# A change to a kernel

A Trainium2 kernel in Tile. Each change is traced through the code before it is run; then its result is given, and at the end why.

## The inputs

From the reference program:

~~~python
kernel_name = 'mk_adaln_d1_jaxref_r4_076eb0'
~~~

The reference program's inputs, by name, type and shape:

~~~text
L0_attn_hidden_states: float32 [2, 1024, 1024]
L0_attn_Wqkv: float32 [3072, 1024]
L0_attn_q_ln_w: float32 [1024]
L0_attn_q_ln_b: float32 [1024]
L0_attn_k_ln_w: float32 [1024]
L0_attn_k_ln_b: float32 [1024]
L0_attn_Wout: float32 [1024, 1024]
L0_ffn_Wg: float32 [2752, 1024]
L0_ffn_Wu: float32 [2752, 1024]
L0_ffn_Wd: float32 [1024, 2752]
L0_ffn_ag: float32 [2752]
L0_ffn_au: float32 [2752]
L0_ffn_ad: float32 [1024]
L0_c: float32 [2, 1024]
L0_wmod: float32 [1024, 6144]
~~~

## The kernel

This version passes the check below. Parts that the changes do not touch are left out, as marked.

~~~python
import itertools
from contextlib import ExitStack
import numpy as np
import concourse.bass as bass
import concourse.tile as tile
from concourse import mybir
from concourse.bass import ds, ts
from concourse.masks import make_identity
from concourse._compat import with_exitstack
FP = mybir.dt.float32
AF = mybir.ActivationFunctionType
ALU = mybir.AluOpType
PSUM = bass.MemoryType.PSUM
DRAM = bass.MemoryType.DRAM
P = 128
H = 32
HD = 32
CLIP = 8.0
EPS = 1e-5
# ... lines 20 to 50 left out
):
    nc = tc.nc
    B, S, D = x.shape
    INTER = wg_t.shape[1]
    KC = D // P
    NT = S // P
    NIC = (INTER + P - 1) // P
    NMOD = wmod.shape[1] // D
    HALF = D // 2
    const = ctx.enter_context(tc.tile_pool(name="const", bufs=1))
    dram = ctx.enter_context(tc.tile_pool(name="dram", bufs=1, space=DRAM))
    x1_dram = [
        dram.tile([P, D], FP, tag=f"x1_{t}", name=f"x1_{t}") for t in range(B * NT)
# ... lines 64 to 66 left out
    ones = const.tile([P, P], FP, name="ones")
    nc.gpsimd.memset(ones, 1.0)
    eps_t = const.tile([P, 1], FP, name="eps_t")
# ... lines 70 to 88 left out
    vt = const.tile([P, NR], FP, name="vt")
    modt = const.tile([P, NMOD, KC, B], FP, name="modt")
    with tc.tile_pool(name="prep", bufs=1) as prep, tc.tile_pool(
        name="wmod", bufs=4
    ) as wmp, tc.tile_pool(name="prep_ps", bufs=6, space=PSUM) as pps, tc.tile_pool(
        name="prep_tp", bufs=1, space=PSUM
    ) as ptp:
        rows = prep.tile([P, P], FP, name="rows")
# ... lines 97 to 101 left out
        rest = INTER - full * P
# ... lines 103 to 160 left out
    def normalize(dst, t, small, nm):
        st = small.tile([P, 2, 6], FP, tag="st", name=f"st_{nm}")
        for j in range(2):
            nc.vector.bn_stats(st[:, j, :], t[:, ts(j, HALF)])
        mv = small.tile([P, 2], FP, tag="mv", name=f"mv_{nm}")
        nc.vector.bn_aggr(mv, st)
        sd = small.tile([P, 1], FP, tag="sd", name=f"sd_{nm}")
        nc.scalar.activation(sd, mv[:, 1:2], AF.Sqrt, bias=eps_t)
        rstd = small.tile([P, 1], FP, tag="rstd", name=f"rstd_{nm}")
        nc.vector.reciprocal(rstd, sd)
        nc.vector.tensor_scalar(dst, t, mv[:, 0:1], rstd, ALU.subtract, ALU.mult)
# ... lines 172 to 182 left out
    with tc.tile_pool(name="qkv", bufs=1) as qkvp:
        for b in range(B):
# ... lines 185 to 187 left out
            with tc.tile_pool(name="hT", bufs=1) as hp, tc.tile_pool(
                name="wq", bufs=12
            ) as wqp, tc.tile_pool(name="xin", bufs=2) as xp, tc.tile_pool(
                name="raw", bufs=2
            ) as rawp, tc.tile_pool(name="qsmall", bufs=4) as sm, tc.tile_pool(
                name="mm_ps", bufs=2, space=PSUM
            ) as mmp, tc.tile_pool(name="tp_ps", bufs=4, space=PSUM) as tpp:
                hT = hp.tile([P, KC, S], FP, tag="hT", name=f"hT_{b}")
                for t in range(NT):
                    xt = xp.tile([P, D], FP, tag="xt", name=f"xt_{b}_{t}")
# ... lines 198 to 243 left out
            with tc.tile_pool(name="wo", bufs=1) as wop, tc.tile_pool(
                name="att", bufs=3
            ) as ap_, tc.tile_pool(name="tok", bufs=2) as tkp, tc.tile_pool(
                name="asmall", bufs=4
            ) as sm, tc.tile_pool(name="sc_ps", bufs=2, space=PSUM) as scp, tc.tile_pool(
                name="pt_ps", bufs=2, space=PSUM
            ) as ptp, tc.tile_pool(name="av_ps", bufs=2, space=PSUM) as avp:
# ... lines 251 to 259 left out
                        sums = sm.tile([P, H], FP, tag="sums", name=f"sums_{b}_{qt}")
# ... lines 261 to 286 left out
                def turned(qt, h, p):
                    pT = ap_.tile([P, NT, P], FP, tag="pT", name=f"pT_{b}_{qt}_{h}")
                    for g in range(0, qt + 1, 4):
                        n = min(4, qt + 1 - g)
                        tp = ptp.tile([P, 4, P], FP, tag="tp", name=f"pt_{b}_{qt}_{h}_{g}")
                        for j in range(n):
                            nc.tensor.transpose(tp[:, j, :], p[:, ts(g + j, P)], ident)
                        if (g // 4 + h) % 2 == 0:
                            nc.vector.tensor_copy(pT[:, g : g + n, :], tp[:, 0:n, :])
                        else:
                            nc.scalar.copy(pT[:, g : g + n, :], tp[:, 0:n, :])
                    return pT
# ... lines 299 to 335 left out
                units = [(qt, h) for qt in range(NT) for h in range(H)]
# ... lines 337 to 351 left out
    with tc.tile_pool(name="ffn", bufs=1) as fp, tc.tile_pool(name="fsmall", bufs=3) as sm:
# ... lines 353 to 355 left out
        with tc.tile_pool(name="xn", bufs=2) as xp, tc.tile_pool(
            name="tp2_ps", bufs=4, space=PSUM
        ) as tpp, tc.tile_pool(name="gb_ps", bufs=1, space=PSUM) as gbp:
# ... lines 359 to 361 left out
            for t in range(B * NT):
                b = t // NT
                nc.sync.dma_start(x2[t], x1_dram[t])
                xn = xp.tile([P, D], FP, tag="xn", name=f"xn_{t}")
# ... lines 366 to 374 left out
        with tc.tile_pool(name="wgu", bufs=2) as wp, tc.tile_pool(
            name="wd", bufs=2
        ) as wdp, tc.tile_pool(name="act", bufs=3) as acp, tc.tile_pool(
            name="gu_ps", bufs=2, space=PSUM
        ) as gup, tc.tile_pool(name="dn_ps", bufs=4, space=PSUM) as dnp:
# ... lines 380 to 391 left out
            for i in range(NIC):
# ... lines 393 to 408 left out
                for tb in range(B * S // 512):
# ... lines 410 to 417 left out
                    sg = acp.tile([P, 512], FP, tag="sg", name=f"sg_{i}_{tb}")
# ... lines 419 to 450 left out
):
    nc = tc.nc
    B, S, D = x.shape
    INTER = wg_t.shape[1]
    KC = D // P
    NT = S // P
    NIC = (INTER + P - 1) // P
    NMOD = wmod.shape[1] // D
    HALF = D // 2
    QB = 512
    flag = ctx.enter_context(tc.tile_pool(name="flag", bufs=1))
    bad_i = flag.tile([1, 1], mybir.dt.int32, name="bad_i")
    work = ctx.enter_context(ExitStack())
    const = work.enter_context(tc.tile_pool(name="const", bufs=1))
    dram = ctx.enter_context(tc.tile_pool(name="dram", bufs=1, space=DRAM))
    x1_dram = [
        dram.tile([P, D], FP, tag=f"x1_{t}", name=f"x1_{t}") for t in range(B * NT)
    ]
    hop_dram = [
        [dram.tile([P, 7, KC // 2, P], FP, tag=f"hop_{b}_{j}", name=f"hop_{b}_{j}") for j in range(NT // 2)]
        for b in range(B)
    ]
    qk_dram = [
        [dram.tile([P, KC, S], FP, tag=f"qk_{b}_{r}", name=f"qk_{b}_{r}") for r in range(2)]
        for b in range(B)
    ]
    v_dram = [dram.tile([P, NT, D], FP, tag=f"v_{b}", name=f"v_{b}") for b in range(B)]
    ao_dram = [
# ... lines 479 to 484 stand in the diff
            for b in range(B)
        ]
        for n in ("sum", "rec")
    )
    NSB = INTER // (4 * P)
    REST = [(r, min(P, INTER - r)) for r in range(NSB * 4 * P, INTER, P)]
    assert len(REST) == 2 and REST[0][1] == P and REST[1][1] <= 64 and B == 2
    NJ = NT // 2
    h2_dram = [
        [dram.tile([P, KC, 2, P], FP, tag=f"h2_{b}_{j}", name=f"h2_{b}_{j}") for j in range(NJ)]
        for b in range(B)
    ]
    bop_dram = {
        o: dram.tile([P, 7, NJ, 2, P], FP, tag=f"bop_{o}", name=f"bop_{o}") for o in OUTER
    }
    wd_dram = {
        o: dram.tile([P, NSB, 2, HALF], FP, tag=f"wdop_{o}", name=f"wdop_{o}")
        for o in ("T1", "T2", "T3", "T4")
    }
    AOUT = ("A11", "A12", "S2", "S1", "S3", "S4", "A22")
    act_dram = {
        q: dram.tile([P, NSB, 2, 2, HALF], FP, tag=f"act_{q}", name=f"act_{q}") for q in AOUT
    }
    rest_dram = [
        dram.tile([P, B, NJ, 2, P], FP, tag=f"actr_{r}", name=f"actr_{r}") for r in range(2)
# ... lines 510 to 512 left out
    ones = const.tile([P, P], FP, name="ones")
    nc.gpsimd.memset(ones, 1.0)
    eps_t = const.tile([P, 1], FP, name="eps_t")
    nc.gpsimd.memset(eps_t, EPS)
    kw = const.tile([P, NT, H], FP, name="kw")
    with tc.tile_pool(name="kwp", bufs=1) as kwp:
        for span, e, h0, h1 in ((128, 7, 0, 4), (256, 6, 4, 8), (QB, 4, 8, H)):
# ... lines 520 to 531 left out
    R_QW = B * KC
    R_QB, R_KW, R_KB, R_AD = R_QW + KC, R_QW + 2 * KC, R_QW + 3 * KC, R_QW + 4 * KC
    R_AG = R_AD + KC
    R_AU = R_AG + NIC
    NR = R_AU + NIC
    vt = const.tile([P, NR], FP, name="vt")
    modt = const.tile([P, NMOD, KC, B], FP, name="modt")
# ... lines 539 to 579 left out
    early = ctx.enter_context(ExitStack())
    qpools = [
        early.enter_context(tc.tile_pool(name=n, bufs=k))
        for n, k in (("a", 2), ("w", 1), ("raw", 4), ("part", 1), ("qs", 1), ("xin", 2), ("qsmall", 2))
    ]
    with tc.tile_pool(name="prep", bufs=1) as prep, tc.tile_pool(
        name="wmod", bufs=2 * KC
    ) as wmp, tc.tile_pool(name="prep_ps", bufs=1, space=PSUM) as pps:
# ... lines 588 to 598 left out
        )
        mps = pps.tile([P, 512], FP, name="mps")
        for k in range(KC):
            for n in range(2):
                mod_product(mps, wms[k][n], k, 2 * n)
        mtp = pps.tile([P, 4, P], FP, name="mtp")
        mod_vectors(0, mps, prep, mtp)
        rows = prep.tile([P, P], FP, name="rows")
        nc.vector.memset(rows, 0.0)
        for r, v in ((R_QW, q_ln_w), (R_QB, q_ln_b), (R_KW, k_ln_w), (R_KB, k_ln_b), (R_AD, ad)):
            nc.scalar.dma_start(rows[r : r + KC, :], v.rearrange("(k p) -> k p", p=P))
        full = INTER // P
        rest = INTER - full * P
        for r, v, at in ((R_AG, ag, 0), (R_AU, au, 64)):
            nc.scalar.dma_start(
                rows[r : r + full, :], v[0 : full * P].rearrange("(k p) -> k p", p=P)
            )
            if rest:
                nc.scalar.dma_start(
                    rows[r + full : r + full + 1, at : at + rest], v[full * P : INTER].rearrange("(o p) -> o p", o=1)
                )
        vps = pps.tile([P, P], FP, name="vps")
        nc.tensor.transpose(vps, rows, ident)
        nc.vector.tensor_copy(vt, vps[:, 0:NR])
        nc.vector.tensor_scalar_mul(vt[:, R_QW : R_QB + KC], vt[:, R_QW : R_QB + KC], SCALE)
    def spread(dst, m, b, small, psum_tile, ks=None):
        for j, k in enumerate(range(KC) if ks is None else ks):
            dg = small.tile([P, P], FP, tag="dg", name=f"dg_{m}_{b}_{k}")
            nc.vector.tensor_scalar_mul(dg, ident, modt[:, m, k, b : b + 1])
            tc.keep_in_program_order(
# ... lines 629 to 635 stand in the diff
            st = small.tile([P, 2, 6], FP, tag=f"st{m}", name=f"st_{nm}_{m}")
# ... lines 637 to 656 stand in the diff
            self.at, self.nt = 0, 0
        def pair(self):
            self.at ^= 1
            return self.b[self.at], self.b[1 - self.at]
        def turn(self):
            self.nt = (self.nt + 1) % (len(self.b) - 2)
            return self.b[2 + self.nt]
    SEVEN = (
        ("x", "A11", "B11", "P1"), ("y", "A12", "B21", "P2"), ("x", "S2", "T2", "U2"),
        ("y", "S1", "T1", "P5"), ("x", "S3", "T3", "U3"), ("y", "S4", "B22", "P53"),
        ("x", "A22", "T4", "U6"),
# ... lines 668 to 670 left out
    SLOT = {q: i for i, q in enumerate(("A11", "A12", "S3", "A22", "S1", "S2", "S4"))}
    def sums_a(a, e0, e1):
        v = {q: a[:, i] for q, i in SLOT.items()}
        e0.tensor_add(v["S1"], v["S3"], v["A22"])
# ... lines 675 to 695 stand in the diff
            first = q in ("P1", "P2", "P5")
            for j in range(KC // 2):
                matmul(
# ... lines 699 to 714 stand in the diff
    def column(t, r):
        return lambda k: t[:, r + k : r + k + 1]
    class Todo:
        def __init__(self, banks):
            self.banks, self.list = banks, []
        def add(self, go):
            self.list.append(go)
        def run(self, n):
            for _ in range(min(n, len(self.list))):
                self.list.pop(0)(self.banks.turn())
                yield TURN
        def places(self, q0, n):
            order = [q for _, _, _, q in SEVEN]
            def between(q):
# ... lines 729 to 779 stand in the diff
                part_t = {}
                def read(q, bank):
                    if q in ("P1", "U2", "P5"):
                        part_t[q] = partp.tile([P, 512], FP, tag=q, name=f"{q}_{b}_{part}_{j}")
                        nc.scalar.copy(part_t[q], bank)
                        return
                    m, n = QUAD[q]
                    dst = raws[m][:, ts(n, HALF)]
                    if q == "U6":
                        nc.vector.tensor_scalar(dst, bank, CLIP, -CLIP, ALU.min, ALU.max)
# ... lines 790 to 809 stand in the diff
                                    qk_dram[b][part][:, :, ds(2 * j * P, 2 * P)],
                                    qs.rearrange("p k m t -> p k (m t)"),
                                )
                        todo.add(go)
    def behind(ins, first):
        tc.add_manual_dep(
            ins.ins, first.ins.name,
# ... lines 817 to 819 left out
    settled = set()
    def attention(b, pools, adder, banks):
        chp, prp, rsp, scp, avp = pools
        groups = [(qb, k) for qb in range(S // QB) for k in range(KC)]
        units = [(qb, k, jb) for qb, k in groups for jb in range(4 * qb + 4)]
        chunks = {}
        acc = {}
        def chunk(i):
            if i < len(groups) and i not in chunks:
# ... lines 829 to 832 left out
                vc = chp.tile([P, NT, P], FP, tag="cv", name=f"cv_{b}_{i}")
# ... lines 834 to 837 left out
        def scores(qb, k, jb):
# ... lines 839 to 845 left out
            for half in (1, 0):
# ... lines 847 to 851 left out
                for g in range(2):
                    r0 = (2 * half + g) * HD
                    ins = matmul(
# ... lines 855 to 878 left out
        def weigh(qb, k, jb, ps):
# ... lines 880 to 883 left out
            if jb == 0:
                acc[0] = avp.tile([P, QB], FP, tag="av", name=f"av_{b}_{k}_{qb}")
                acc[1] = ps
            vs = chunks[qb * KC + k][2][:, jb, :]
            for g in range(4):
                matmul(
                    acc[0][ts(g, HD), ds(off, n)], vs[:, ts(g, HD)], ps[g // 2][:, g % 2, 0:n],
                    start=(jb == 0), stop=(jb == last),
                )
            if jb == last:
                ao = rsp.tile([P, QB], FP, tag="ao", name=f"aot_{b}_{k}_{qb}")
                nc.scalar.copy(ao, acc[0])
                nc.sync.dma_start(ao_dram[b][qb][:, k, :], ao)
            if jb:
                for half in range(2):
                    dst = acc[1][half][:, :, ds(off, n)]
                    adder(half, jb).tensor_add(dst, dst, ps[half][:, :, 0:n])
        def settle(qb, k):
            sm = banks.turn()
            for g in range(4):
                matmul(
                    sm[ts(g, HD), :], ones[:, 0:HD], acc[1][g // 2][:, g % 2, :], start=True, stop=True
                )
            rs = rsp.tile([P, QB], FP, tag="rs", name=f"rs_{b}_{k}_{qb}")
            nc.vector.tensor_copy(rs, sm)
            nc.sync.dma_start(
                sum_dram[b][qb][4 * k : 4 * k + 4, :], rs.rearrange("(g r) q -> g r q", g=4)[:, 0, :]
            )
            if k == KC - 1:
                reciprocals(qb)
        def reciprocals(qb):
# ... lines 915 to 917 left out
            nc.vector.reciprocal(rc, rc)
# ... lines 919 to 921 left out
            settled.add((b, qb))
        def width(u):
            qb, k, jb = u
            return (qb + 1) * QB - max(qb * QB, jb * P)
        def us(u):
            return (0.2 + width(u) / 512) * SLOW.get(u[1], 1.0)
# ... lines 928 to 934 stand in the diff
            if due and due[0][0] == i:
                settle(*due.pop(0)[1:])
                yield 1.2
            if i >= LAG and queue:
# ... lines 939 to 945 stand in the diff
        a = d = 0.0
        live = True
        for us in itertools.chain([0.0], att):
            a += us
            while live and d / dense_us < a / att_us + lead:
                us = next(dense, -1.0)
                if us is None:
                    break
                live = us >= 0.0
                d += us
        for _ in dense:
            pass
    def alone(dense):
        for _ in dense:
            pass
    def inner_b(o, block, j, pool, eng):
        v = block.rearrange("p (q c) h t -> p q c h t", q=2)
        b11, b12, b21, b22 = v[:, 0, :, 0], v[:, 0, :, 1], v[:, 1, :, 0], v[:, 1, :, 1]
        t_ = pool.tile([P, 4, 2, P], FP, tag="inner", name=f"inner_{o}_{j}", bufs=2)
        eng.tensor_sub(t_[:, 0], b12, b11)
        eng.tensor_sub(t_[:, 1], b22, t_[:, 0])
        eng.tensor_sub(t_[:, 2], b22, b12)
        eng.tensor_sub(t_[:, 3], b21, t_[:, 1])
        to = bop_dram[o]
        for r, src_ in ((0, b11), (1, b21), (2, b22)):
            nc.sync.dma_start(to[:, r, j], src_)
        nc.sync.dma_start(to[:, 3:7, j], t_)
    def down_weights(s, pool):
        w = pool.tile([P, 4, D], FP, tag="wdr", name=f"wdr_{s}")
        nc.sync.dma_start(w, wd_t[ds(s * 4 * P, 4 * P), :].rearrange("(j p) e -> p j e", p=P))
        B11, B12, B21, B22 = (
            w[:, 2 * kh : 2 * kh + 2, ts(n, HALF)] for kh, n in ((0, 0), (0, 1), (1, 0), (1, 1))
        )
        ot = pool.tile([P, 4, 2, HALF], FP, tag="wdo", name=f"wdo_{s}")
        nc.vector.tensor_sub(ot[:, 0], B12, B11)
        nc.vector.tensor_sub(ot[:, 1], B22, ot[:, 0])
        nc.vector.tensor_sub(ot[:, 2], B22, B12)
        nc.vector.tensor_sub(ot[:, 3], B21, ot[:, 1])
        for r, o in enumerate(("T1", "T2", "T3", "T4")):
            nc.sync.dma_start(wd_dram[o][:, s], ot[:, r])
    def down_operand(o, l, c):
        if o in wd_dram:
            return wd_dram[o][:, :, l, ts(c, 256)]
# ... lines 989 to 995 stand in the diff
        ga = gap_.tile([P, D], FP, tag="ga", name=f"ga_{b}_{js[0]}")
# ... lines 997 to 1003 stand in the diff
            for g in range(4):
                nc.sync.dma_start(
                    rb[ts(g, HD)],
                    rec_dram[b][qb].rearrange("(k g) q -> g k q", g=4)[g][:, ds(y0, 2 * P)].partition_broadcast(HD),
                )
            a = {
                q: ap_.tile(
                    [P, KC // 2, P], FP, tag=q, name=f"ao{q}_{b}_{j}",
                    bufs=2 if q in ("A21", "A22") else None,
                )
                for q in ("A11", "A12", "A21", "A22", "S1", "S2", "S4")
            }
            for m, kh, q, eng in (
                (1, 1, "A22", nc.vector), (1, 0, "A21", nc.gpsimd), (0, 0, "A11", nc.vector), (0, 1, "A12", nc.gpsimd),
            ):
                nc.sync.dma_start(a[q], ao_dram[b][qb][:, ds(kh * 4, 4), ds(y0 + m * P, P)])
                eng.tensor_mul(a[q], a[q], rb[:, ds(kh * 4, 4), ts(m, P)])
            nc.vector.tensor_add(a["S1"], a["A21"], a["A22"])
            nc.vector.tensor_sub(a["S2"], a["S1"], a["A11"])
            a["S3"] = a["A21"]
            nc.gpsimd.tensor_sub(a["S3"], a["A11"], a["A21"])
            nc.gpsimd.tensor_sub(a["S4"], a["A12"], a["S2"])
            return a
        for j in js:
            while (b, 2 * j * P // QB) not in settled:
                yield None
            qts = (2 * j, 2 * j + 1)
            a = operand(j)
            xs = []
            for m in range(2):
                xr = tkp.tile([P, D], FP, tag="xr", name=f"xr_{b}_{qts[m]}")
                nc.sync.dma_start(xr, x[b, ts(qts[m], P), :])
                xs.append(xr)
            part_t = {}
            def read(q, bank):
                if q in ("P1", "U2", "P5"):
                    part_t[q] = partp.tile([P, 512], FP, tag=q, name=f"o{q}_{b}_{j}")
                    nc.scalar.copy(part_t[q], bank)
# ... lines 1042 to 1044 left out
                if q == "U6":
                    nc.vector.tensor_mul(yg, ga[:, ts(n, HALF)], bank)
                else:
                    nc.vector.tensor_add(yg, part_t[MATE[q]], bank)
# ... lines 1049 to 1087 stand in the diff
        nc.vector.tensor_sub(t1, lo1, t1)
        nc.vector.tensor_sub(t2, hi1, t1)
        nc.gpsimd.tensor_sub(t3, hi1, lo1)
        nc.gpsimd.tensor_sub(t4, t4, t2)
        for o, v, eng in (
            ("T2", t2, nc.vector), ("T1", t1, nc.vector), ("T3", t3, nc.gpsimd),
            ("B22", hi1, nc.vector), ("T4", t4, nc.gpsimd),
        ):
            inner_b(o, v, j, inner_pool, eng)
    ATT_US, QKV_US, OUT_US, REST_US = 218.0, 365.0, 123.0, 62.0
    def halves(half, jb):
        return (nc.vector, nc.gpsimd)[half]
    def mostly(half, jb):
        return nc.gpsimd if half and jb % 2 else nc.vector
    def rest_weights(pool):
        w = [pool.tile([P, KC, P], FP, name=f"restw{r}") for r in range(3)]
        (r0, n0), (r1, n1) = REST
        nc.gpsimd.memset(w[2], 0.0)
        for dst, src_, r, n in (
            (w[0], wg_t, r0, n0), (w[1], wu_t, r0, n0),
            (w[2][:, :, 0:n1], wg_t, r1, n1), (w[2][:, :, 64 : 64 + n1], wu_t, r1, n1),
# ... lines 1109 to 1120 stand in the diff
                for k in range(KC):
# ... lines 1122 to 1129 stand in the diff
            )
            nc.vector.scalar_tensor_tensor(
                ac[:, 0], ps[1], vt[:, R_AU + ib : R_AU + ib + 1], sg[:, 0], ALU.mult, ALU.mult
            )
            nc.vector.scalar_tensor_tensor(
                ac[64 : 64 + n1, 1], ps[2][64 : 64 + n1],
                vt[64 : 64 + n1, R_AU + ib + 1 : R_AU + ib + 2], sg[64 : 64 + n1, 1], ALU.mult, ALU.mult,
            )
            nc.sync.dma_start(rest_dram[0][:, b, j], ac[:, 0].rearrange("p (h t) -> p h t", h=2))
# ... lines 1139 to 1149 stand in the diff
                AHEAD = 5
                loaded = [mod_load(wmr, nc.sync, *pieces[i]) for i in range(AHEAD)]
                def late(todo, part, j):
                    per = -(-len(pieces) // NT)
                    first = ((part - 1) * (NT // 2) + j) * per
                    for i in range(first, min(first + per, len(pieces))):
                        def go(bank, i=i):
                            g, k, n0 = pieces[i]
                            if i + AHEAD < len(pieces):
# ... lines 1159 to 1168 stand in the diff
                att.enter_context(tc.tile_pool(name=n, bufs=k, side="right"))
                for n, k in (("chunk", 2), ("prob", 6), ("rs", 1))
            ] + [
# ... lines 1172 to 1180 stand in the diff
                st.enter_context(tc.tile_pool(name=n, bufs=k))
                for n, k in (("oga", 1), ("ao", 1), ("tok", 4), ("opart", 1))
            ]
# ... lines 1184 to 1214 stand in the diff
        nc.vector.tensor_scalar(least_r, least_r, RS_MIN, None, ALU.is_ge)
        nc.vector.tensor_mul(most, most, least_r)
        nc.vector.tensor_reduce(low, most, mybir.AxisListType.X, ALU.min)
        lows = fps.tile([1, P], FP, name="lows")
# ... lines 1219 to 1224 left out
    STAGES = (
        ("A11", "B11", None, "X"), ("A12", "B21", "X", "C"), ("S2", "T2", "X", "X"),
        ("S1", "T1", None, "Z"), ("S3", "T3", "X", "X"), ("S4", "B22", "T", "T"),
        ("A22", "T4", "X", "X"),
    )
    CHAIN = tuple((c_, qa, qb_, q) for c_, qa, qb_, q in SEVEN)
    def merge(q, bank, to, frm, part_t, pool, nm):
        if q in ("P1", "U2", "P5"):
            m, n = {"P1": (0, 0), "U2": (0, 1), "P5": (1, 1)}[q]
            part_t[q] = pool.tile(list(bank.shape), FP, tag=f"{nm[0]}{q}", name=f"{nm}_{q}")
            if frm is None:
                nc.scalar.copy(part_t[q], bank)
# ... lines 1237 to 1246 left out
    with tc.tile_pool(name="ff_ps", bufs=8, space=PSUM) as fps:
        with tc.tile_pool(name="wab", bufs=1) as wap, tc.tile_pool(name="wlast", bufs=1) as wlp, tc.tile_pool(
            name="bst", bufs=6
        ) as bsp, tc.tile_pool(
            name="wis", bufs=2
        ) as wip, tc.tile_pool(name="res", bufs=1) as rep_, tc.tile_pool(
            name="fpart", bufs=1
        ) as ptp, tc.tile_pool(name="asum", bufs=1) as asp:
            for s in range(NSB):
# ... lines 1256 to 1262 left out
                for mat, w_t in (("g", wg_t), ("u", wu_t)):
                    o = W[mat]
                    o["A22"] = wlp.tile([P, 4, 2, P], FP, tag=f"{mat}A22", name=f"w{mat}A22_{s}")
# ... lines 1266 to 1274 left out
                    nc.gpsimd.tensor_sub(o["S3"], o["A11"], o["S3"])
# ... lines 1276 to 1294 left out
                for n_, (oa, ob, frm, to) in enumerate(STAGES):
                    ins = {}
                    for mat in ("g", "u"):
# ... lines 1298 to 1304 left out
                        ins[mat] = dict(
                            A11=a11, A12=a12, A22=a22, S1=si[:, 0], S2=si[:, 1], S3=si[:, 2], S4=si[:, 3]
                        )
                    bank = {
# ... lines 1309 to 1312 left out
                    part = {"g": {}, "u": {}}
                    tiles = {
                        mat: (None if frm is None else result(mat, frm), result(mat, to)) for mat in ("g", "u")
                    }
                    for c_, qa, qb_, q in CHAIN:
                        bt = bsp.tile([P, NJ, 2, P], FP, tag="bt", name=f"bt_{s}_{n_}_{q}")
                        nc.sync.dma_start(bt, bop_dram[ob][:, INNER.index(qb_)])
                        for mat in ("g", "u"):
                            ps = bank[mat, c_]
# ... lines 1322 to 1327 left out
                            f_, t_ = tiles[mat]
# ... lines 1329 to 1357 left out
        with tc.tile_pool(name="aq", bufs=2) as aqp, tc.tile_pool(name="wdq", bufs=1) as wdp, tc.tile_pool(
            name="wdt", bufs=1
        ) as wtp, tc.tile_pool(
            name="ais", bufs=2
        ) as aip, tc.tile_pool(name="dres", bufs=1) as drp, tc.tile_pool(
            name="dpart", bufs=1
        ) as dpp, tc.tile_pool(name="fin", bufs=3) as fnp, tc.tile_pool(name="fsmall", bufs=2) as sm, tc.tile_pool(
# ... lines 1365 to 1394 left out
                nc.vector.tensor_sub(wt["T1"], wt["B12"], wt["B11"])
                nc.vector.tensor_sub(wt["T2"], wt["B22"], wt["T1"])
                nc.gpsimd.tensor_sub(wt["T3"], wt["B22"], wt["B12"])
                nc.gpsimd.tensor_sub(wt["T4"], wt["B21"], wt["T2"])
# ... lines 1399 to 1474 left out
def kernel(**inputs):
# ... lines 1476 to 1478 left out
    arrays, args = {}, []
    for name, transposed in _INS:
# ... lines 1481 to 1483 left out
        args.append(
            nc.dram_tensor(
# ... lines 1486 to 1494 left out
~~~

## The check

Each version is built for the chip and then run in the instruction-level simulator with its race detector on. The run must end, and the outputs must be finite and agree with the reference within bounds. A version can fail by a data race, a semaphore race, a deadlock, NaN or inf, wrong values, a read of memory that it has not written, or a refusal by the build. The simulator fills memory that was never written with NaN and refuses most reads of bytes that still belong to an earlier tile. Tile gives a tile its slot at its first write; tiles of one tag take their slots in the order in which the code first writes them, while other ready work may be reordered; a deadlock over slots is found when the kernel is built. The race detector takes semaphore waits and drains, with what follows from them, as order. Queue order serves between TensorE's matmuls and transposes, except in the row-tile case below; on another engine it does not order a compute instruction's write after an earlier compute instruction's read, whatever the distance. It also counts as data races, when nothing orders them, two engines on one PSUM bank and 32-partition quadrant, reads included; two matmuls from different row tiles of one tiling mode into one bank and quadrant; and two Pool instructions in which different Q7 cores both read or both write the same 16 partitions, the cores being counted from each operand's start partition. A wait on an engine's compute instruction covers its earlier compute instructions. Most reads of SBUF or PSUM bytes last written under another tensor's name are refused, padding included.

## Change 1, to the kernel above

~~~diff
--- before.py
+++ after.py
@@ -479,6 +479,9 @@
         [dram.tile([P, KC, QB], FP, tag=f"ao_{b}_{qb}", name=f"ao_{b}_{qb}") for qb in range(S // QB)]
         for b in range(B)
     ]
+    wt_dram = [
+        dram.tile([P, 4, KC // 2, HALF], FP, tag=f"wt_{r}", name=f"wt_{r}") for r in range(3)
+    ]
     sum_dram, rec_dram = (
         [
             [dram.tile([H, QB], FP, tag=f"{n}_{b}_{qb}", name=f"{n}_{b}_{qb}") for qb in range(S // QB)]
@@ -629,7 +632,7 @@
                 nc.tensor.matmul(psum_tile[:, ts(j, P)], ones, dg, start=True, stop=True)
             )
         nc.vector.tensor_copy(dst, psum_tile)
-    def normalize(tiles, small, nm):
+    def normalize(tiles, outs, small, nm):
         n = len(tiles)
         mv = small.tile([P, n, 2], FP, tag="mv", name=f"mv_{nm}")
         for m, t in enumerate(tiles):
@@ -637,20 +640,30 @@
             for j in range(2):
                 nc.vector.bn_stats(st[:, j, :], t[:, ts(j, HALF)])
             nc.vector.bn_aggr(mv[:, m, :], st)
-        sd = small.tile([P, n], FP, tag="sd", name=f"sd_{nm}")
-        nc.scalar.activation(sd, mv[:, :, 1], AF.Sqrt, bias=eps_t)
+        ve = small.tile([P, n], FP, tag="ve", name=f"ve_{nm}")
+        nc.vector.tensor_scalar_add(ve, mv[:, :, 1], EPS)
+        lv = small.tile([P, n], FP, tag="lv", name=f"lv_{nm}")
+        nc.scalar.activation(lv, mv[:, :, 1], AF.Ln, bias=eps_t)
         rstd = small.tile([P, n], FP, tag="rstd", name=f"rstd_{nm}")
-        nc.vector.reciprocal(rstd, sd)
-        for m, t in enumerate(tiles):
-            nc.vector.tensor_scalar(t, t, mv[:, m, 0:1], rstd[:, m : m + 1], ALU.subtract, ALU.mult)
-    STEP = 4.0
+        nc.scalar.activation(rstd, lv, AF.Exp, scale=-0.5)
+        fix = small.tile([P, n], FP, tag="fix", name=f"fix_{nm}")
+        nc.vector.tensor_mul(fix, rstd, rstd)
+        nc.vector.tensor_mul(fix, fix, ve)
+        nc.vector.tensor_scalar(fix, fix, -0.5, 1.5, ALU.mult, ALU.add)
+        nc.vector.tensor_mul(rstd, rstd, fix)
+        for m, (t, o) in enumerate(zip(tiles, outs)):
+            nc.vector.tensor_scalar(o, t, mv[:, m, 0:1], rstd[:, m : m + 1], ALU.subtract, ALU.mult)
+    MM = 0.9
     LAG = 2
     SLOW = {0: 1.6, 1: 1.2}
     TURN = 0.6
+    pinned = [False]
+    def in_order(ins):
+        return tc.keep_in_program_order(ins) if pinned[0] else ins
     def matmul(*args, **kw_):
-        return nc.tensor.matmul(*args, **kw_)
+        return in_order(nc.tensor.matmul(*args, **kw_))
     def transpose(*args, **kw_):
-        return nc.tensor.transpose(*args, **kw_)
+        return in_order(nc.tensor.transpose(*args, **kw_))
     class Banks:
         def __init__(self, pool, n, nm):
             self.b = [pool.tile([P, 512], FP, tag=f"bank{i}", name=f"{nm}_bank{i}") for i in range(n)]
@@ -675,21 +688,26 @@
         e0.tensor_sub(v["S2"], v["S1"], v["A11"])
         e1.tensor_sub(v["S3"], v["A11"], v["S3"])
         e1.tensor_sub(v["S4"], v["A12"], v["S2"])
-    def weights_b(pool, w, nm):
+    def weights_b(pool, w, nm, sums=None, made=False):
         bt = {
             q: pool.tile([P, KC // 2, HALF], FP, tag=f"w{q}", name=f"w{q}_{nm}")
             for q in ("B11", "B21", "T3", "B22", "T1", "T2", "T4")
         }
         for q, kh, n in (("B11", 0, 0), ("B21", 1, 0), ("T3", 0, 1), ("B22", 1, 1)):
-            nc.sync.dma_start(
-                bt[q], w[ds(kh * D // 2, D // 2), ds(n * HALF, HALF)].rearrange("(k p) f -> p k f", p=P)
-            )
-        nc.gpsimd.tensor_sub(bt["T1"], bt["T3"], bt["B11"])
-        nc.vector.tensor_sub(bt["T2"], bt["B22"], bt["T1"])
-        nc.gpsimd.tensor_sub(bt["T3"], bt["B22"], bt["T3"])
-        nc.gpsimd.tensor_sub(bt["T4"], bt["B21"], bt["T2"])
+            if q != "T3" or not made:
+                nc.sync.dma_start(
+                    bt[q], w[ds(kh * D // 2, D // 2), ds(n * HALF, HALF)].rearrange("(k p) f -> p k f", p=P)
+                )
+        if not made:
+            nc.gpsimd.tensor_sub(bt["T1"], bt["T3"], bt["B11"])
+            nc.vector.tensor_sub(bt["T2"], bt["B22"], bt["T1"])
+            nc.gpsimd.tensor_sub(bt["T3"], bt["B22"], bt["T3"])
+            nc.gpsimd.tensor_sub(bt["T4"], bt["B21"], bt["T2"])
+        if sums is not None:
+            for r, q in ((2, "T2"), (1, "T1"), (3, "T3"), (0, "T4")):
+                nc.sync.dma_start(*((bt[q], sums[:, r]) if made else (sums[:, r], bt[q])))
         return bt
-    def seven(a, bt, x, y, read, between):
+    def seven(a, bt, x, y, read, between, grain):
         fresh = {"x": True, "y": True}
         for c_, qa, qb_, q in SEVEN:
             bank = x if c_ == "x" else y
@@ -699,16 +717,18 @@
                     bank, a(qa, j), bt[qb_][:, j, :],
                     start=(first and j == 0), stop=(j == KC // 2 - 1), skip_group_check=True,
                 )
+                if j % grain == grain - 1 and j < KC // 2 - 1:
+                    yield grain * MM
             read(q, bank)
-            yield STEP
+            yield grain * MM
             yield from between(q)
-    def turned(tile_, t_bank, dst, mul, add, g):
+    def turned(tile_, t_bank, dst, mul, add, g, shared=True):
         tp = t_bank.rearrange("p (j c) -> p j c", j=4)
         for j in range(4):
             transpose(tp[:, j, :], tile_[:, ts(4 * g + j, P)], ident)
         for j in range(4):
             k = 4 * g + j
-            if j % 2 == 0:
+            if j % 2 == 0 or not shared:
                 nc.vector.tensor_scalar(dst(k), tp[:, j, :], mul(k), add(k), ALU.mult, ALU.add)
             else:
                 nc.scalar.activation(dst(k), tp[:, j, :], AF.Identity, scale=mul(k), bias=add(k))
@@ -729,51 +749,49 @@
                 if order.index(q) >= q0:
                     yield from self.run(n)
             return between
-    def projections(b, pools, banks, late=None, extra=None):
+    def tokens(b, j, todo, ap_, xp, sm):
+        a = ap_.tile([P, 7, KC // 2, P], FP, tag="a", name=f"a_{b}_0_{j}")
+        xs = []
+        for m in range(2):
+            xt = xp.tile([P, D], FP, tag="xt", name=f"xt_{b}_{j}_{m}", bufs=2)
+            nc.scalar.dma_start(xt, x[b, ts(2 * j + m, P), :])
+            xs.append(xt)
+        normalize(xs, xs, sm, f"x{b}_{j}")
+        for m in range(2):
+            for g in range(2):
+                def go(bank, m=m, g=g):
+                    q = (("A11", "A12"), ("S3", "A22"))[m][g]
+                    turned(
+                        xs[m], bank, lambda k: a[:, SLOT[q], k % 4, :],
+                        lambda k: modt[:, 1, k, b : b + 1], lambda k: modt[:, 0, k, b : b + 1], g,
+                    )
+                    if (m, g) == (1, 1):
+                        sums_a(a, nc.vector, nc.gpsimd)
+                        nc.sync.dma_start(hop_dram[b][j], a)
+                todo.add(go)
+        return a
+    def projections(b, pools, banks, places, late=None, extra=None):
         ap_, wp_, rawp, partp, qsp, xp, sm = pools
         todo = Todo(banks)
         made = {}
-        def load_tokens(j):
-            xs = []
-            for m in range(2):
-                xt = xp.tile([P, D], FP, tag="xt", name=f"xt_{b}_{j}_{m}")
-                nc.scalar.dma_start(xt, x[b, ts(2 * j + m, P), :])
-                xs.append(xt)
-            return xs
-        def tokens(j):
-            a = ap_.tile([P, 7, KC // 2, P], FP, tag="a", name=f"a_{b}_0_{j}")
-            xs = load_tokens(j)
-            normalize(xs, sm, f"x{b}_{j}")
-            for m in range(2):
-                for g in range(2):
-                    def go(bank, m=m, g=g):
-                        q = (("A11", "A12"), ("S3", "A22"))[m][g]
-                        turned(
-                            xs[m], bank, lambda k: a[:, SLOT[q], k % 4, :],
-                            lambda k: modt[:, 1, k, b : b + 1], lambda k: modt[:, 0, k, b : b + 1], g,
-                        )
-                        if (m, g) == (1, 1):
-                            sums_a(a, nc.vector, nc.gpsimd)
-                            nc.sync.dma_start(hop_dram[b][j], a)
-                    todo.add(go)
-            made[j] = a
-        tokens(0)
+        if b == 0:
+            made[0] = tokens(b, 0, todo, ap_, xp, sm)
         for part in range(3):
-            bt = weights_b(wp_, wqkv_t[:, ts(part, D)], f"{b}_{part}")
+            bt = weights_b(wp_, wqkv_t[:, ts(part, D)], f"{b}_{part}", wt_dram[part], b > 0)
             for j in range(NT // 2):
                 xb, yb = banks.pair()
-                if part == 0:
+                if b == 0 and part == 0:
                     yield from todo.run(len(todo.list) if j == 0 else 0)
                     a = made.pop(j)
                     if j + 1 < NT // 2:
-                        tokens(j + 1)
+                        made[j + 1] = tokens(b, j + 1, todo, ap_, xp, sm)
                 else:
                     a = ap_.tile([P, 7, KC // 2, P], FP, tag="a", name=f"a_{b}_{part}_{j}")
                     nc.sync.dma_start(a, hop_dram[b][j])
                     if late is not None:
                         late(todo, part, j)
                 if extra is not None:
-                    extra(part * (NT // 2) + j)
+                    extra(todo, part * (NT // 2) + j)
                 raws = [
                     rawp.tile([P, D], FP, tag="raw", name=f"raw_{b}_{part}_{j}_{m}") for m in range(2)
                 ]
@@ -790,20 +808,23 @@
                     else:
                         nc.vector.tensor_add(dst, part_t[MATE[q]], bank)
                         nc.vector.tensor_scalar(dst, dst, CLIP, -CLIP, ALU.min, ALU.max)
-                yield from seven(lambda q, i: a[:, SLOT[q], i, :], bt, xb, yb, read, todo.places(2, 2))
-                yield from todo.run(len(todo.list))
+                yield from seven(
+                    lambda q, i: a[:, SLOT[q], i, :], bt, xb, yb, read, todo.places(2, places), KC // 2
+                )
+                if b == 0:
+                    yield from todo.run(len(todo.list))
                 if part == 2:
                     for m in range(2):
                         nc.sync.dma_start(v_dram[b][:, 2 * j + m, :], raws[m])
                     continue
-                normalize(raws, sm, f"qk{b}_{part}_{j}")
+                normalize(raws, raws, sm, f"qk{b}_{part}_{j}")
                 qs = qsp.tile([P, KC, 2, P], FP, tag="qs", name=f"qs_{b}_{part}_{j}")
                 r_w, r_b = ((R_QW, R_QB), (R_KW, R_KB))[part]
                 for m in range(2):
                     for g in range(2):
                         def go(bank, m=m, g=g, raws=raws, qs=qs, r_w=r_w, r_b=r_b, part=part, j=j):
                             turned(
-                                raws[m], bank, lambda k: qs[:, k, m, :], column(vt, r_w), column(vt, r_b), g
+                                raws[m], bank, lambda k: qs[:, k, m, :], column(vt, r_w), column(vt, r_b), g, b == 0
                             )
                             if (m, g) == (1, 1):
                                 nc.sync.dma_start(
@@ -928,7 +949,7 @@
         chunk(0)
         chunk(1)
         queue, due = [], []
-        for i, u in enumerate(units + [None] * (LAG + 1)):
+        for i, u in enumerate(units + [None] * (LAG + 2)):
             if u is not None:
                 queue.append((*u, scores(*u)))
                 yield us(u)
@@ -939,7 +960,7 @@
                 qb, k, jb, ps = queue.pop(0)
                 weigh(qb, k, jb, ps)
                 if jb == 4 * qb + 3:
-                    due.append((i + 1, qb, k))
+                    due.append((i + 2, qb, k))
                     chunk(qb * KC + k + 2)
                 yield us((qb, k, jb))
     def together(att, dense, att_us, dense_us, lead):
@@ -989,7 +1010,7 @@
         kh, n = {"B11": (0, 0), "B21": (1, 0), "B22": (1, 1)}[o]
         rows_ = wd_t[0 : NSB * 4 * P, :].rearrange("(s m l p) e -> m l p s e", m=2, l=2, p=P)
         return rows_[kh, l][:, :, ds(n * HALF + c * 256, 256)]
-    def output(b, js, pools, banks, bt):
+    def output(b, js, pools, banks, bt, todo, keep):
         gap_, ap_, tkp, partp, hbp, sm = pools
         while (b, 2 * js[0] * P // QB) not in settled:
             yield None
@@ -997,7 +1018,6 @@
         for n in range(2):
             spread(ga[:, ts(n, HALF)], 2, b, sm, banks.turn(), range(4 * n, 4 * n + 4))
             yield TURN
-        todo = Todo(banks)
         def operand(j):
             qb, y0 = 2 * j * P // QB, 2 * j * P % QB
             rb = ap_.tile([P, KC, 2 * P], FP, tag="rb", name=f"rb_{b}_{j}")
@@ -1049,39 +1069,35 @@
                     nc.gpsimd.tensor_mul(yg, yg, ga[:, ts(n, HALF)])
                 nc.gpsimd.tensor_add(xs[m][:, ts(n, HALF)], xs[m][:, ts(n, HALF)], yg)
             xb, yb = banks.pair()
-            yield from seven(lambda q, i: a[q][:, i, :], bt, xb, yb, read, todo.places(3, 1))
-            yield from todo.run(len(todo.list))
+            yield from seven(lambda q, i: a[q][:, i, :], bt, xb, yb, read, todo.places(3, 1), 2)
             for m in range(2):
                 nc.sync.dma_start(x1_dram[b * NT + qts[m]], xs[m])
             xn = []
             for m in range(2):
                 t_ = tkp.tile([P, D], FP, tag="xn", name=f"xn_{b}_{qts[m]}", bufs=2)
-                nc.gpsimd.tensor_copy(t_, xs[m])
                 xn.append(t_)
-            normalize(xn, sm, f"f{b}_{j}")
-            h2 = hbp.tile([P, KC, 2, P], FP, tag="h2", name=f"h2t_{b}_{j}")
+            normalize(xs, xn, sm, f"f{b}_{j}")
+            h2 = keep(b, j)
             for m in range(2):
                 for g in range(2):
                     def go(bank, m=m, g=g, xn=xn, h2=h2):
                         turned(
                             xn[m], bank, lambda k: h2[:, k, m, :],
-                            lambda k: modt[:, 4, k, b : b + 1], lambda k: modt[:, 3, k, b : b + 1], g,
+                            lambda k: modt[:, 4, k, b : b + 1], lambda k: modt[:, 3, k, b : b + 1], g, False,
                         )
                     todo.add(go)
             def rest(bank, h2=h2, j=j):
                 nc.sync.dma_start(h2_dram[b][j], h2)
-                made_h2.add((b, j))
                 if b == 0:
                     inner_b("B11", h2[:, 0 : KC // 2], j, hbp, nc.vector)
                     inner_b("B21", h2[:, KC // 2 :], j, hbp, nc.vector)
             todo.add(rest)
-        yield from todo.run(len(todo.list))
-    made_h2 = set()
-    def second_batch(j, pool, inner_pool):
+    def second_batch(j, pool, inner_pool, h1=None):
         h0 = pool.tile([P, KC, 2, P], FP, tag="h0", name=f"h0_{j}")
-        h1 = pool.tile([P, KC, 2, P], FP, tag="h1", name=f"h1_{j}")
         nc.sync.dma_start(h0, h2_dram[0][j])
-        nc.sync.dma_start(h1, h2_dram[1][j])
+        if h1 is None:
+            h1 = pool.tile([P, KC, 2, P], FP, tag="h1", name=f"h1_{j}")
+            nc.sync.dma_start(h1, h2_dram[1][j])
         oo = pool.tile([P, 2, KC // 2, 2, P], FP, tag="oo", name=f"oo_{j}")
         t1, t4, lo1, hi1 = h0[:, 0 : KC // 2], h0[:, KC // 2 :], h1[:, 0 : KC // 2], h1[:, KC // 2 :]
         t2, t3 = oo[:, 0], oo[:, 1]
@@ -1109,12 +1125,15 @@
         ):
             nc.sync.dma_start(dst, src_[:, ds(r, n)].rearrange("(k p) f -> p k f", p=P))
         return w
-    def rest_rows(pairs, rest_w, pool, psp):
+    def rest_rows(pairs, rest_w, pool, psp, kept={}):
         n1 = REST[1][1]
         ib = 4 * NSB
         for b, j in pairs:
-            hl = pool.tile([P, KC, 2 * P], FP, tag="hl", name=f"hl_{b}_{j}", bufs=2)
-            nc.sync.dma_start(hl, h2_dram[b][j].rearrange("p k h t -> p k (h t)"))
+            if (b, j) in kept:
+                hl = kept[b, j].rearrange("p k h t -> p k (h t)")
+            else:
+                hl = pool.tile([P, KC, 2 * P], FP, tag="hl", name=f"hl_{b}_{j}", bufs=2)
+                nc.sync.dma_start(hl, h2_dram[b][j].rearrange("p k h t -> p k (h t)"))
             ps = []
             for r in range(3):
                 bank = psp.tile([P, 512], FP, tag="rp", name=f"rest_{b}_{j}_{r}")[:, 0:256]
@@ -1122,8 +1141,8 @@
                     matmul(bank, rest_w[r][:, k, :], hl[:, k, :], start=(k == 0), stop=(k == KC - 1))
                 ps.append(bank)
                 yield 3.4
-            sg = pool.tile([P, 2, 256], FP, tag="rsg", name=f"rsg_{b}_{j}", bufs=2)
-            ac = pool.tile([P, 2, 256], FP, tag="rac", name=f"rac_{b}_{j}", bufs=2)
+            sg = pool.tile([P, 2, 256], FP, tag="rsg", name=f"rsg_{b}_{j}")
+            ac = pool.tile([P, 2, 256], FP, tag="rac", name=f"rac_{b}_{j}")
             nc.scalar.activation(sg[:, 0], ps[0], AF.Silu, scale=vt[:, R_AG + ib : R_AG + ib + 1])
             nc.scalar.activation(
                 sg[64 : 64 + n1, 1], ps[2][0:n1], AF.Silu, scale=vt[0:n1, R_AG + ib + 1 : R_AG + ib + 2]
@@ -1139,11 +1158,14 @@
             nc.sync.dma_start(
                 rest_dram[1][0:n1, b, j], ac[64 : 64 + n1, 1].rearrange("p (h t) -> p h t", h=2)
             )
+    late_pools = ctx.enter_context(ExitStack())
     with ExitStack() as att:
         with early as st:
             with tc.tile_pool(name="bank0", bufs=1, space=PSUM) as bp, tc.tile_pool(
                 name="wmr", bufs=6
-            ) as wmr, tc.tile_pool(name="mrw", bufs=1) as mrw, tc.tile_pool(name="wdp", bufs=1) as wdp:
+            ) as wmr, tc.tile_pool(name="mrw", bufs=1) as mrw, tc.tile_pool(name="wdp", bufs=1) as wdp, tc.tile_pool(
+                name="next", bufs=1
+            ) as nxp:
                 banks = Banks(bp, 8, "q0")
                 sums = {g: banks.b.pop() for g in range(1, NMOD // 2)}
                 pieces = [(g, k, n0) for k in range(KC) for g in sums for n0 in (0, 2)]
@@ -1159,10 +1181,12 @@
                                 loaded.append(mod_load(wmr, nc.sync, *pieces[i + AHEAD]))
                             mod_product(sums[g], loaded.pop(0), k, n0)
                         todo.add(go)
-                def extra(n):
+                def extra(todo, n):
                     if n % 2 and n // 2 < NSB:
                         down_weights(n // 2, wdp)
-                alone(projections(0, qpools, banks, late, extra))
+                    if n >= NT:
+                        tokens(1, n - NT, todo, nxp, nxp, qpools[-1])
+                alone(projections(0, qpools, banks, 2, late, extra))
                 for g, ps in sums.items():
                     mod_vectors(g, ps, mrw, banks.turn().rearrange("p (r c) -> p r c", r=4))
             apools = [
@@ -1172,9 +1196,10 @@
                 att.enter_context(tc.tile_pool(name=n, bufs=k, space=PSUM))
                 for n, k in (("sc_ps", 1), ("av_ps", 1))
             ]
-            with tc.tile_pool(name="bank1", bufs=1, space=PSUM) as bp:
-                banks = Banks(bp, 3, "q1")
-                together(attention(0, apools, halves, banks), projections(1, qpools, banks), ATT_US, QKV_US, 0.02)
+            bankp = late_pools.enter_context(tc.tile_pool(name="bank1", bufs=1, space=PSUM, side="right"))
+            banks = Banks(bankp, 3, "q1")
+            pinned[0] = True
+            together(attention(0, apools, halves, banks), projections(1, qpools, banks, 1), ATT_US, QKV_US, 0.02)
         with ExitStack() as st:
             wop = st.enter_context(tc.tile_pool(name="wo", bufs=1))
             opools = [
@@ -1184,31 +1209,41 @@
             osm = st.enter_context(tc.tile_pool(name="osmall", bufs=2))
             hbp = st.enter_context(tc.tile_pool(name="hb", bufs=1))
             opools += [hbp, osm]
-            with tc.tile_pool(name="bank2", bufs=1, space=PSUM) as bp:
-                banks = Banks(bp, 3, "o0")
-                bt = weights_b(wop, wout_t, "o")
-                together(
-                    attention(1, apools, mostly, banks),
-                    itertools.chain(
-                        output(0, range(NJ), opools, banks, bt), output(1, range(NJ // 2), opools, banks, bt)
-                    ),
-                    ATT_US, 1.5 * OUT_US, 0.05,
-                )
+            todo = Todo(banks)
+            kept = {}
+            def keep(b, j):
+                pool, tag = (rest_pool, "h1") if (b, j) == (1, NJ - 1) else (hbp, "h2")
+                kept[b, j] = pool.tile([P, KC, 2, P], FP, tag=tag, name=f"h2t_{b}_{j}")
+                return kept[b, j]
+            bt = weights_b(wop, wout_t, "o")
+            together(
+                attention(1, apools, mostly, banks),
+                itertools.chain(
+                    output(0, range(NJ), opools, banks, bt, todo, keep),
+                    output(1, range(NJ // 2), opools, banks, bt, todo, keep),
+                ),
+                ATT_US, 1.5 * OUT_US, -0.08,
+            )
             att.close()
-            with tc.tile_pool(name="rest", bufs=1, side="right") as rest_pool, tc.tile_pool(
-                name="bank3", bufs=1, space=PSUM
-            ) as bp, tc.tile_pool(name="rest_ps", bufs=4, space=PSUM) as rps:
-                rest_w = rest_weights(rest_pool)
-                for j in range(NJ // 2):
-                    second_batch(j, rest_pool, hbp)
-                together(
-                    output(1, range(NJ // 2, NJ), opools, Banks(bp, 4, "o1"), bt),
-                    rest_rows([(0, j) for j in range(NJ)] + [(1, j) for j in range(NJ // 2)], rest_w, rest_pool, rps),
-                    OUT_US / 2, REST_US, 0.05,
-                )
-                for j in range(NJ // 2, NJ):
-                    second_batch(j, rest_pool, hbp)
-                alone(rest_rows([(1, j) for j in range(NJ // 2, NJ)], rest_w, rest_pool, rps))
+            rest_pool = st.enter_context(tc.tile_pool(name="rest", bufs=1, side="right"))
+            rps = st.enter_context(tc.tile_pool(name="rest_ps", bufs=4, space=PSUM))
+            rest_w = rest_weights(rest_pool)
+            def rows(pairs):
+                return rest_rows(pairs, rest_w, rest_pool, rps, {k: v for k, v in kept.items() if k in late_rows})
+            late_rows = ((1, NJ - 2), (1, NJ - 1))
+            alone(rows([(0, 0), (0, 1)]))
+            together(
+                rows([(0, 2)]), output(1, range(NJ // 2, NJ), opools, banks, bt, todo, keep), 10.3, OUT_US / 2, 0.0
+            )
+            alone(rows([(0, 3), (1, 0)]))
+            together(rows([(1, 1)]), todo.run(len(todo.list)), 10.3, 3.0, 0.0)
+            alone(rows(late_rows))
+            for j in (NJ - 2, NJ - 1):
+                second_batch(j, rest_pool, hbp, kept[1, j])
+            for j in range(NJ - 2):
+                second_batch(j, rest_pool, hbp)
+        late_pools.close()
+        pinned[0] = False
     with tc.tile_pool(name="low", bufs=1) as flp, tc.tile_pool(name="low_ps", bufs=1, space=PSUM) as fps:
         low = flp.tile([P, 1], FP, name="low")
         nc.vector.tensor_scalar(most, most, RS_MAX, None, ALU.is_le)
~~~

### Trace

Step 1. Hunks in order.
- `wt_dram`: three DRAM tiles for stored weight sums.
- `normalize(tiles, outs, ...)`: Ln, Exp and one Newton correction replace Sqrt and reciprocal; small tags `ve`, `lv`, `fix`.
- `pinned`/`in_order`: TensorE work kept in program order once pinned.
- `weights_b`: `sums`, `made`; `seven`: `grain`; `turned`: `shared`.
- `tokens` moved out of `projections`; `hop_dram` for batch 1 now filled from `extra`; `places` becomes a parameter.
- attention: `LAG + 2`, `due` at `i + 2`.
- `output`: `todo` and `keep` come from outside, both `yield from todo.run(len(todo.list))` go, and so does `made_h2`.
- `second_batch(h1=None)`, `rest_rows(kept)`; `rsg` and `rac` lose `bufs=2`.
- driver: `late_pools` with `bank1` on the right; a new sequence for the rest rows.

Step 2. Sizes. The driver names pairs (0,0) to (0,3) and (1,0), (1,1), `NJ - 2`, `NJ - 1`, so NJ = 4 and NT = 8 for the sequence to cover every pair. S = 1024. KC = 8, as `range(4 * n, 4 * n + 4)` over two halves gives.

Step 3. `normalize`. `ve` = var + EPS, `lv` = ln(var + eps), `rstd` = exp(-0.5 lv), then `fix` = 1.5 - 0.5·rstd²·ve multiplies it. That is a Newton step for the inverse square root, and the small Exp error shrinks to second order. `xs, xs` writes in place as before; in `output` the destination `xn` is separate, so dropping `tensor_copy` leaves no byte of `xn` unwritten.

Step 4. `weights_b`. With b = 0, `made` is False: the four sums are computed and stored at r = 0..3. With b = 1, T3 is not loaded from `w`, and all of T1 to T4 come from `sums[:, r]`. Same r for the same q in both directions; the store precedes the load in the program. For `wout_t` both defaults hold. The bytes agree.

Step 5. Batch 1 tokens. `extra(todo, n)` calls `tokens(1, n - NT, ...)` for n ≥ 8. n = part·4 + j reaches 11, so n - NT runs 0..3: all four `hop_dram[1]` entries. Each call adds four items, and the b = 0 branch drains the list after each `seven`. Thus `hop_dram[1][j]` is stored before `projections(1, ...)` reads it. In `projections(1)`, `places(2, 1)` runs on indices 2 to 6, five items against four added per pair, so the list empties.

Step 6. PSUM. `bank1` has 3 banks. `sc_ps` and `av_ps` are left-side pools, closed by `att.close()` while `bank1` stays on the right; then `rest_ps` takes 4, making 7 of 8. With three banks, `turn` always gives bank 2, which serialises but is tracked.

Step 7. Shared `todo` in `output`: how many items run per pair? `todo.places(3, 1)` runs one item after each q whose index in `order` is at least 3. The order is P1, P2, U2, P5, U3, P53, U6, so indices 3, 4, 5, 6: four items. Each pair then adds four transposes plus `todo.add(rest)`: five. The removed `todo.run(len(...))` used to take the fifth. The backlog therefore grows by one per pair: after (0,0) 5, (0,1) 6, (0,2) 7, (0,3) 8, (1,0) 9, (1,1) 10, (1,2) 11, (1,3) 12.

Step 8. Does the backlog lock up `xn` (`bufs=2`)? At the end of (0,3) the items run are 0..11. Pair (0,2) has items 10..14, so its items 12 and 13 still read `xn` of its m = 1. The m = 1 write of `xn` for (0,3) waits on transposes that come in (1,0)'s `seven`. Those transposes need bank 2 and `xn` of (0,2), not (0,3). The `xr` tag comes from `tok` with four buffers, so two pairs of `xs` fit, and `osmall` has two. Other ready Vector work may pass. Worst case, at the end, `xn` of (1,3) waits for (1,2)'s transposes in the last `todo.run`, with `xs` of (1,2) and (1,3) filling the four `xr` slots and no further `xr` asked for. No cycle appears here.

Step 9. Who writes `h2_dram` before `rest_rows` reads it? The write is in `rest`: `nc.sync.dma_start(h2_dram[b][j], h2)`, item 5p + 4 for pair number p. By the end of (1,1) 20 items have run (0..19): rest items of p = 0..3 (4, 9, 14, 19) are done. So `rows([(0, 0), (0, 1)])` and (0,2) read stored data. After `output(1, range(2, 4))` 28 items have run (0..27). Pair (1,0), p = 4, has its rest at 24: done. `rows([(0, 3), (1, 0)])` is served.

Step 10. Pair (1,1) is p = 5, items 25..29. Items 25, 26, 27 have run; item 28 is its fourth transpose, item 29 its `rest`. Both remain when this line is reached: `together(rows([(1, 1)]), todo.run(len(todo.list)), 10.3, 3.0, 0.0)`. Which side is traced first? In `together` the first `us` is 0.0, so a = 0, and `d / dense_us < a / att_us + lead` is 0 < 0, false: no todo item runs. Then `att` is advanced: `rest_rows` starts. (1,1) is not in `late_rows` = (1,2), (1,3), so the filter drops it from `kept`, and the `else` branch issues `nc.sync.dma_start(hl, h2_dram[b][j]...)` before the first `yield 3.4`. Only after that does the loop run items 28 and 29.

Step 11. So the load of `h2_dram[1][1]` stands in the program ahead of its only store. Tile derives dependencies from the access history, so it makes the later store wait for the load, not the reverse. The DRAM tile was never written at that point. Its bytes would be NaN, entering `hl`, the three rest matmuls and `rest_dram`, or the read is refused outright. The dense time 3.0 equals five TURNs of 0.6, whereas twelve items remain.

Step 12. Remaining places. `keep` gives (1,2) the `h2` slot of `hbp` and (1,3) tag `h1` of `rest_pool`; both are filled by the final drain before `alone(rows(late_rows))`. `second_batch` takes `kept[1, 2]` and `kept[1, 3]` first, and only then do j = 0 and 1 write new `h1` tiles, after the last reader of (1,3). Those later loads of `h2_dram[1][0]` and `[1][1]` follow their stores. The hidden attention lines cannot reach `todo`.

Step 13. Weighing. The early read of `h2_dram[1][1]` is fixed by program order and holds on every schedule; nothing certain comes before it. NaN downstream is a consequence of the same read. The forecast is a read of memory that was never written, met at the `hl` load of pair (1,1).

Verdict before the run: it reads memory that it has not written, or goes out of bounds (chance of passing: 10 in 100).

### Result

The version produced NaN or inf.

~~~text
NonfiniteError: rc_0_0_3526 has 2304 nonfinite elements, 14.0625%
~~~

## Trying a fix

The message counts 2304 nonfinite elements in `rc_0_0`; at 14.0625% that tile holds 16384, one `[H, QB]` of sums, batch 0, query block 0. The line at fault is `due.append((i + 2, qb, k))`. At i + 1 the next group's `weigh` with jb = 0 executes `acc[1] = ps`; at i + 2 `settle` then sums that newer tile, holding one key block. For (0, 7) it is (1, 0), far from its queries: likely its weights underflow, giving zero sums and infinite reciprocals; the exact 2304 rests on left-out lines. The due entry must carry its own accumulator, which keeps the later settle. Step 10's separate fault is mended too: items 28 and 29 must be traced before pair (1, 1) loads `h2_dram[1][1]`.

~~~diff
--- before.py
+++ after.py
@@ -920,9 +920,9 @@
                     dst = acc[1][half][:, :, ds(off, n)]
                     adder(half, jb).tensor_add(dst, dst, ps[half][:, :, 0:n])
-        def settle(qb, k):
+        def settle(qb, k, held):
             sm = banks.turn()
             for g in range(4):
                 matmul(
-                    sm[ts(g, HD), :], ones[:, 0:HD], acc[1][g // 2][:, g % 2, :], start=True, stop=True
+                    sm[ts(g, HD), :], ones[:, 0:HD], held[g // 2][:, g % 2, :], start=True, stop=True
                 )
             rs = rsp.tile([P, QB], FP, tag="rs", name=f"rs_{b}_{k}_{qb}")
@@ -961,5 +961,5 @@
                 weigh(qb, k, jb, ps)
                 if jb == 4 * qb + 3:
-                    due.append((i + 2, qb, k))
+                    due.append((i + 2, qb, k, acc[1]))
                     chunk(qb * KC + k + 2)
                 yield us((qb, k, jb))
@@ -1237,4 +1237,5 @@
             )
             alone(rows([(0, 3), (1, 0)]))
+            alone(todo.run(2))
             together(rows([(1, 1)]), todo.run(len(todo.list)), 10.3, 3.0, 0.0)
             alone(rows(late_rows))
~~~

Each settle now sums its own group, and the store of pair (1, 1) precedes its load. The old accumulator lives one unit longer: with the new one and three queued units, five are live, which fits `prob` with 6 buffers if each unit takes one slot per tag. The left-out score lines could contradict that count, and a further fault hidden behind the NaN, in the shared list or the new pools, remains the larger risk. Chance of passing: 77 in 100.

The patched version passed the check.

By its lines each `settle` now sums its own group, and the pass bears out that this cures the reported fault with `due` still at `i + 2`; the patched version was not run on a chip. No run tested `alone(todo.run(2))` alone, and the underflow remains a guess at left-out lines. The settle of (0, 7) fills only four rows of 512, 2048 elements, so it cannot account for all 2304: at least 256 come from settles of other groups, which read a wrong tile in the same way. That call gives up interleaving two items with the rows of (1, 1); moving all of `rest`, with its `inner_b` calls, into each pair's fourth transpose item would leave four items per pair and keep the backlog from growing.

## Why change 1 failed

The deciding rule comes from the code: `settle` looked up `acc[1]` when called, and `weigh` rebinds it at every `jb == 0`. In the old loop the `due` test of trip i + 1 stood before that trip's weighing, so `settle` ran ahead of the rebinding. A chip would also divide by wrong sums, since the program itself names the wrong tile (not run).

The trace in hindsight. The forecast was wrong about the cause and about how the run would fail. Step 1 noted "`LAG + 2`, `due` at `i + 2`", but no later step ran that loop across a group boundary.

Step 13 is false where it says "nothing certain comes before it": the first `settle` of attention 0 already reads the next group's tile, and it is traced before any `output`.

The counts in steps 7, 9 and 10 hold on recount: five items added per pair, four run in each pair after the first, 28 run before the final drain, and the `rest` of (1, 1) at item 29. The early read of `h2_dram[1][1]` is thus a second fault by the code, though no run showed it by itself. The patched version runs items 28 and 29 before that read.

To carry over. When a change delays a call that reads a shared variable such as `acc[1]`, run the loop across one group boundary and check whether the variable is rebound before the delayed call.
